# A change to a kernel

A Trainium2 kernel in raw Bass. Each change is traced through the code before it is run; then its result is given, and at the end why.

## The inputs

From the reference program:

~~~python
kernel_name = 'mk_gnn_preln_d2_gnn_r8_d529f2'
~~~

The reference program's inputs, by name, type and shape:

~~~text
x: float32 [6250, 512]
src: int32 [100000]
dst: int32 [100000]
L0_gnn_W: float32 [8, 512, 64]
L0_gnn_att_w: float32 [8, 128]
L1_gnn_norm1_g: float32 [512]
L1_gnn_norm1_b: float32 [512]
L1_gnn_norm2_g: float32 [512]
L1_gnn_norm2_b: float32 [512]
L1_gnn_W_conv: float32 [512, 512]
L1_gnn_b_conv: float32 [512]
L1_gnn_Wq: float32 [512, 512]
L1_gnn_Wk: float32 [512, 512]
L1_gnn_Wv: float32 [512, 512]
L1_gnn_Wo: float32 [512, 512]
L1_gnn_proj: float32 [256, 64]
~~~

## The kernel

This version passes the check below. Parts that the changes do not touch are left out, as marked.

~~~python
from contextlib import ExitStack
import concourse.bass as bass
from concourse import mybir
P = 128
F32 = mybir.dt.float32
BF16 = mybir.dt.bfloat16
I32 = mybir.dt.int32
I16 = mybir.dt.int16
ALU = mybir.AluOpType
ACT = mybir.ActivationFunctionType
AX_X = mybir.AxisListType.X
N = 6250
E = 100000
D = 512
KD = D // P
H, O = 8, 64
TILES = (N + P - 1) // P
# ... lines 18 to 25 left out
COLS = 1024
# ... lines 27 to 38 left out
PAD_SPAN = COLS // 4
assert N <= PAD_MINOR and 2 * (P - 1) + PAD_SPAN <= min(N, 1 << 10) and PAD_COLS <= PAD_SPAN
AD_W = 14 * D
assert EDGE_ROWS * EDGE_COLS == E and 2 * PAD_COLS >= LOT - 1 and 2 * TILES <= P and P * COLS == 1 << ALL_BITS
SB = COLS // P
# ... lines 44 to 46 left out
CHUNKS_B = CHUNK_ROWS * SB
LR = SB // 2
ROWS1 = (CHUNKS_B // 2 + TILES - 1) // LR
LOTS1 = ROWS1 * LR
# ... lines 51 to 65 left out
    def __init__(self, sem, names, first=0):
        self.sem, self.names, self.n = sem, list(names), 0
        self.at = {name: first + i + 1 for i, name in enumerate(self.names)}
        assert len(self.at) == len(self.names)
    def done(self, instruction, name):
        assert self.names[self.n] == name, (self.names[self.n], name)
        self.n += 1
        instruction.then_inc(self.sem, 1)
    def wait(self, engine, name):
        engine.wait_ge(self.sem, self.at[name])
def build(nc, x, src, dst, W0, att_w, norm1_g, norm1_b, norm2_g, norm2_b, W_conv, b_conv, Wq, Wk, Wv, Wo, proj, out):
    with ExitStack() as ctx:
# ... lines 78 to 81 left out
        def sem(name):
            return ctx.enter_context(nc.semaphore(name))
        v, s, g, pet = nc.vector, nc.scalar, nc.gpsimd, nc.tensor
# ... lines 85 to 97 left out
        onehot = sb("onehot", [P, 2, SB, P], F32)
# ... lines 99 to 109 left out
        iota_row = sb("iota_row", [P, P], F32)
        iota_col = sb("iota_col", [P, 1], F32)
        iota_pad = sb("iota_pad", [P, PAD_COLS], F32)
        pad_keys = sb("pad_keys", [P, PAD_SPAN], I32)
        ones = sb("ones", [P, H], F32)
        half = sb("half", [P, 2], F32)
        one_b = sb("one_b", [P, 1], BF16)
        part = sb("part", [P, 4], I32)
        padc = sb("padc", [P, 4], F32)
# ... lines 119 to 133 left out
        ident_b = ident_bf[:, :]
        small = sb("small", [P, 96], F32)
        def part_of(at, width):
            return big[:, at:at + width]
        rows_flat = part_of(0, SB * D)
        rows2_flat = part_of(SB * D, SB // 2 * D)
        ad_flat = part_of(SB * D + SB // 2 * D, AD_W)
        keys_flat = part_of(SB * D + SB // 2 * D + AD_W, 2 * COLS)
# ... lines 142 to 174 left out
        psA = pb("psA", [P, COLS], F32)
        psB = pb("psB", [P, COLS], F32)
        psCD = pb("psCD", [P, 3 * 512], F32)
        psC, psD = psCD[:, 0:COLS], psCD[:, COLS:3 * 512]
        psE = pb("psE", [P, 512], F32)
# ... lines 180 to 210 left out
        for flat, at in spaces.values():
# ... lines 212 to 248 left out
        class Sort:
            def __init__(self, name, bufs, ps, copied, own_stages):
                self.bufs, self.ps, self.copied = bufs, ps, copied
# ... lines 252 to 262 left out
        sortA = Sort("A", keysA, psA[:, :], wk1[:, 0:COLS // 2], sum(range(1, ROW_BITS + 1)))
# ... lines 264 to 271 left out
        assert sum(DENSE_AT.values()) == TILES - 3
# ... lines 273 to 296 left out
        weighted = sem("weighted")
        late_known = sem("late_known")
        late_weighted = sem("late_weighted")
        lot_ps = sem("lot_ps")
        onehot_b = onehot[:, :, :, :].rearrange("p q b n -> p (q b n)").bitcast(BF16)[:, 1::2].rearrange(
# ... lines 302 to 308 stand in the diff
        FREE_CHUNKS = SB * D // ROW_W
        RUN_STEPS, CARRY_STEPS, TOP_STEPS = 4, 6, 7
        MASKS_16 = 32
        head_cols = acc_flat.rearrange("p (t h w) -> p t h w", t=TILES, w=HO)
        class Batch:
# ... lines 314 to 345 left out
        xlast = ad_flat[:, 13 * D:14 * D]
        BLOCK_W = KD * (P + 1)
        h1_near, h1_far = (flat.rearrange("p (q k c) -> p q k c", k=KD, c=P + 1) for flat in (
            rows_flat[:, 4 * D:4 * D + 3 * BLOCK_W], ad_flat[:, 0:3 * BLOCK_W]))
        h1_blocks = [h1_near[:, q, :, :] for q in range(3)] + [h1_far[:, q, :, :] for q in range(KEPT - 3)]
        def gram_ps(k):
            return psB[:, k * (P + 1):(k + 1) * (P + 1)] if k < KD - 1 else psB[:, D:D + P + 1]
        GROUPS = [(0, 2), (2, 8), (8, 16), (16, 24), (24, 32), (32, 40), (40, 45), (45, TILES)]
        def group_of(t):
            return next(n for n, (first, end) in enumerate(GROUPS) if first <= t < end)
# ... lines 356 to 358 left out
        assert TILES == 4 * QUADS + 1
# ... lines 360 to 362 left out
        def load_nodes(sp, b):
            sp.dma_start(nodes_all[:, :, :], slot_nodes[bass.ds(b(2, 0), 2), :].unsqueeze(0)
                         .broadcast_to([P, 2, COLS])).then_inc(rows_loaded, 16)
        def load_masks_of_two(sp, b):
# ... lines 367 to 369 left out
            sp.dma_start(chunk_marks[0:H, :, :, :].rearrange("p k u c -> p (k u c)"),
                         chunk_table[bass.ds(b(1, 0), 2), :, :].rearrange("(o k) u c -> o (k u c)", o=1)
                         .broadcast_to([H, 4 * CH])).then_inc(masks_in, 16)
# ... lines 373 to 419 left out
        def layer0_gpsimd(pool):
            def gather_batch(b, under_sort=False):
                for q in range(2):
# ... lines 423 to 425 left out
                    for a in range(LOTS):
                        pool.wait_ge(lot_ps, b(LB, q * LOTS + a + 1))
                        pool.sem_inc(hold, 1)
                        for u in (2 * a, 2 * a + 1):
                            if under_sort and b.c == 0 and q * SB + u == FREE_CHUNKS:
                                pool.wait_ge(slots_stored, 16 * (1 + H + 2))
                            g.indirect_dma_start(ring[:, b.k, q * SB + u, :], None, feat_table,
                                                 bass.IndirectOffsetOnAxis(ap=idx[:, 2 * b.k + q, u:u + 1], axis=0)).then_inc(rows_arrived[b.k], 16)
            gather_batch(batch(0), True)
            gather_batch(batch(1), True)
            with pool.Fori(1, BATCHES // 2) as i:
                for c in range(2):
# ... lines 438 to 444 stand in the diff
                g.tensor_tensor(row, row, maxd[:, bass.ds(t, 1), :].rearrange("p a h -> p (a h)").unsqueeze(2)
                                .broadcast_to([P, H, O]), ALU.mult).then_inc(x_scaled, 1)
            with pool.Fori(0, TILES) as t:
                scale_sums(t)
            layer1_gpsimd(pool)
        def layer0_scalar(act, link, links, clear_rest):
            def put_indices(minor_t, r, q, signal):
                s.copy(idx[:, q, :], minor_t[:, :, bass.ds(r, 1)].rearrange("p b a -> p (b a)")).then_inc(signal, 1)
            def keep_parts(b):
                act.wait_ge(look_ps, b(2, 2))
                wait_count(act, logit_done, b(1, 0))
                s.copy(parts[:, :, :, :].rearrange("p n c h -> p c n h"),
                       look_ps_of.rearrange("p q b n h -> p (q b) n h")).then_inc(parts_kept, 1)
            def keep_onehot(b, q):
                act.wait_ge(turned_ps, b(2, q + 1))
                s.copy(onehot[:, q, :, :].rearrange("p b n -> p (b n)"), onehot_ps).then_inc(onehot_ready, 1)
# ... lines 461 to 475 left out
            def feed(b, this=None):
# ... lines 477 to 480 left out
                act.sem_inc(hold, 1)
                wait_count(act, weights_turned, b(1, 0))
                s.copy(dst_logit.rearrange("p (c h) -> p c h", h=H), ring[:, b.k, :, ACC_W:ROW_W]).then_inc(dst_kept, 1)
                act.wait_ge(logit_done, b(1, 1))
                s.copy(logit, logit_ps).then_inc(logit_kept, 1)
# ... lines 486 to 502 left out
            s.copy(sorted_nodes, wk1.bitcast(I32)).then_inc(sortB_done, 1)
# ... lines 504 to 510 left out
        def layer0_vector(dve, link, links):
            def make_onehotT(b, q):
# ... lines 513 to 515 left out
                v.tensor_scalar(onehotT[q], nodes_all[:, q, :], iota_col[:, 0:1], None,
                                ALU.is_equal).then_inc(onehotT_ready, 1)
# ... lines 518 to 534 left out
            def carry_runs(b):
# ... lines 536 to 546 left out
                v.tensor_scalar(node_row[0:H, :], iota_row[0:H, :], first_node[:, bass.ds(b(1, 0), 1)], None,
                                ALU.is_equal).then_inc(carry_step, 1)
# ... lines 549 to 621 left out
            dve.sem_inc(lot_added, ADD_CREDIT)
# ... lines 623 to 735 left out
        maxd_flat = maxd[:, :, :].rearrange("p t h -> p (t h)")
# ... lines 737 to 743 left out
        values = keys_flat[:, 0:NT * H * (DH + 1)].rearrange("p (t h d) -> p t h d", t=NT, h=H)
        uk = ad_flat[:, 4 * D:12 * D].rearrange("p (h t m) -> p h t m", h=H, t=NT)
        qfT = ad_flat[:, 4 * D:4 * D + 2 * MT * MAXN].rearrange("p (q t n) -> p q t n", q=2, t=MT)
# ... lines 747 to 754 left out
        dg = small[:, 16:48]
        mxk = small[:, 48:56]
        mxq = small[:, 56:72]
# ... lines 758 to 783 left out
        vecs = alphas[:, :, :].rearrange("p t c -> p (t c)")
        g1c, b1c = vecs[:, 0:KD], vecs[:, 4:4 + KD]
        mean_c, var_c, scale_c, shift_c, sd_c = (vecs[:, 8 + 4 * n:12 + 4 * n] for n in range(5))
        shift_rows, bias_rows = (ad_flat[:, (4 + n) * D:(5 + n) * D] for n in range(2))
        shift_wide = moment_space[:, 0:D].rearrange("p (k m) -> p k m", k=KD)
        y_ps = psB[:, :].rearrange("p (q d) -> p q d", q=2)
        bn1_sd = sem("bn1_sd")
        bn1_step = sem("bn1_step")
        VAR_STEP = 9
        squares_on_diagonal = moment_space[:, 0:D].rearrange("p (k c) -> p k c", k=KD)
# ... lines 794 to 800 stand in the diff
        assert places == [D * n + (6 * D if n >= STEP_AT else 0) for n in range(RING1)] and CHUNK_CYCLE * SB == RING1
        assert places[STEP_AT + SB] == SB * D + SB // 2 * D + AD_W
        class Row:
            def __init__(self, i, c, cycle=CYCLE):
                self.i, self.c, self.q, self.cycle = i, c, c % 2, cycle
            def __call__(self, per, plus):
                return self.c * per + plus if self.i is None else self.i * (self.cycle * per) + (self.c * per + plus)
            def turn(self, per, plus):
                n = self.c // self.cycle
                return n * per + plus if self.i is None else self.i * per + plus
            def ahead(self, n):
# ... lines 812 to 825 stand in the diff
        release = table_rows[0:1, LOTS1:LOTS1 + RELEASES].rearrange("p (r u) -> p r u", u=2)
        place_of_lot = table_rows[32:33, 0:LOTS1].rearrange("p (r b) -> p r b", b=LR)
        quads = table_rows[64:65, 0:LOTS1 // 2]
# ... lines 829 to 859 stand in the diff
                    do(Row(i, c, cycle))
            for c in range(rows // cycle * cycle, rows):
                do(Row(None, c, cycle))
        def load_places(engine, r, first):
            _, at = nc.values_load_multi_w_load_instructions(
                place_of_lot[:, bass.ds(r, 1), first:first + 4].rearrange("p r b -> p (r b)"), engines=[engine.engine], min_val=0,
                max_val=places[-1], skip_runtime_bounds_check_because="the table holds the places of the ring")
            return at
        def load_count(engine, table, r, n, most):
            return engine.value_load(table[:, bass.ds(r, 1), n:n + 1].rearrange("p r u -> p (r u)"), min_val=1, max_val=most)
        idx3 = sem("idx3")
        h_arrived = [sem(f"h_arrived{n}") for n in range(GROUPS1)]
        onehot1_ready = sem("onehot1_ready")
        lot1_ps = sem("lot1_ps")
        lot1_added = sem("lot1_added")
        rowsf = rows_flat
# ... lines 876 to 898 left out
        x1_places = [place[:, n * D:(n + 1) * D] for place, count in
                     ((rows2_flat, 4), (wk_flat, 4), (ad_flat[:, 10 * D:], 4), (keys_flat[:, 2 * D:], 2)) for n in range(count)]
# ... lines 901 to 907 left out
        scale_ps2, shift_ps2 = psB[:, 0:D], psB[:, D:2 * D]
        scale2, shift2, mean2, var2, sd2, g2c, b2c = (vecs[:, 28 + KD * n:28 + KD * (n + 1)] for n in range(7))
        total_rows = [psC[:, n * D:(n + 1) * D] for n in range(2)]
# ... lines 911 to 920 left out
        def layer1_sync(sp):
# ... lines 922 to 925 left out
            sp.dma_start(bias_rows, row_of(b_conv).broadcast_to([P, D])).then_inc(bc_loaded, 16)
# ... lines 927 to 930 left out
            with sp.Fori(0, RELEASES // 2) as i:
                for u in range(2):
                    sp.wait_ge(lot1_ps, load_count(sp, release, i, u, LOTS1 + LOT1_CREDIT))
                    sp.sem_inc(freed, 1)
            sp.wait_ge(lot1_added, ADD1_CREDIT + LOTS1)
# ... lines 936 to 941 left out
            with sp.Fori(0, DENSE_PAIRS - 1) as i:
                for q in range(2):
                    sp.wait_ge(y_ready, i * 2 + (q + 1))
                    sp.dma_start(h_in[:, q, :], h1_table[bass.ds(i * (2 * P) + (2 + q) * P, P), :]).then_inc(hc_in[q], 16)
# ... lines 946 to 958 left out
        def layer1_gpsimd(pool):
# ... lines 960 to 972 left out
            pool.sem_inc(hold, 1)
            def gather_row(r):
# ... lines 975 to 977 left out
                for hf in range(2):
                    if r.i is not None or r.c >= CHUNK_CYCLE:
                        pool.wait_ge(freed, r(2, hf + 1 - GROUPS1))
                    pool.sem_inc(hold, 1)
                    for b in range(4 * hf, 4 * hf + 4):
                        place = places[(r.c * SB + b) % RING1]
                        g.indirect_dma_start(big[:, place:place + D], None, h1_table,
                                             bass.IndirectOffsetOnAxis(ap=idx[:, r.c % CHUNK_CYCLE, b:b + 1], axis=0)).then_inc(
# ... lines 986 to 993 left out
            pool.wait_ge(lot1_added, ADD1_CREDIT + LOTS1)
            g.memset(ysum, 0.0).then_inc(pool_link, 1)
            g.memset(ysum2, 0.0).then_inc(pool_link, 1)
            pool.wait_ge(pool_link, 1 + LR + 2)
# ... lines 998 to 1001 left out
            with pool.Fori(0, DENSE_PAIRS) as i:
                for q in range(2):
                    pool.wait_ge(y_kept, i * 2 + (q + 1))
                    pool.sem_inc(hold, 1)
                    add_y(i * 2 + q, q)
                    pool.wait_ge(y_summed, i * 4 + (2 * q + 2))
                    pool.sem_inc(hold, 1)
# ... lines 1009 to 1015 left out
        def layer1_scalar(act, link, links, put_indices):
# ... lines 1017 to 1022 left out
            def deviations(n):
                first, end = GROUPS[n]
                act.wait_ge(moments, n + 1)
                s.activation(stat[:, 2, first:end], var1[:, first:end], ACT.Sqrt, bias=small[:, 0:1]).then_inc(var1_ready, 1)
# ... lines 1027 to 1074 left out
            s.copy(table_rows[0:1, 0:HALF1], psD[0:1, 0:HALF1])
            PA.done(s.copy(table_rows[0:1, HALF1:LOTS1], psE[0:1, 0:HALF1]), "tiles")
# ... lines 1077 to 1088 left out
            PP.wait(act, f"select{LR - 1}")
            for n, ps in enumerate((psD, psE)):
                ins = s.copy(nodeB[:, n::2, 0:ROWS1].rearrange("p b r -> p r b"),
                             ps[:, 0:LOTS1].rearrange("p (r b) -> p r b", b=LR))
# ... lines 1093 to 1098 left out
            for c in range(CHUNK_CYCLE):
# ... lines 1100 to 1106 left out
            for h in hs:
                SPE.wait(act, f"qfT{h}")
                done(s.copy(qfT[:, h % 2, :, :].rearrange("p t n -> p (t n)"), psC[:, h % 2 * 512:h % 2 * 512 + 512]), f"qfT{h}")
# ... lines 1110 to 1114 left out
            done(s.copy(attnT.rearrange("p k n -> p (k n)"), psA[:, :]), "aT")
            act.wait_ge(bn1_step, VAR_STEP)
            s.activation(sd_c, var_c, ACT.Sqrt, bias=small[:, 0:1]).then_inc(bn1_sd, 1)
            SPE.wait(act, "wo")
            done(s.copy(hattn.rearrange("p t d -> p (t d)"), psA[:, :]), "wo")
            def pass_on(r):
                for u in range(2):
                    act.wait_ge(h_arrived[(2 * r.c + u) % GROUPS1], r.turn(64, 64))
# ... lines 1123 to 1133 stand in the diff
                    act.wait_ge(conv_ps, t - 1)
                s.copy(aggT[:, q, :], psC[:, q * 512:(q + 1) * 512]).then_inc(aggT_ready, 1)
            def keep_y(t, q, first=False):
                act.wait_ge(y_ready, t + 1)
                act.sem_inc(hold, 1)
                if not first:
                    act.wait_ge(y_summed, t * 2 - 2)
                s.activation(ysq[:, q, :], acc[:, bass.ds(t, 1), 0:D].rearrange("p a d -> p (a d)"),
# ... lines 1142 to 1153 left out
            s.activation(sd2, var2, ACT.Sqrt, bias=small[:, 0:1]).then_inc(bn2_sd, 1)
        def layer1_vector(dve, link, links):
# ... lines 1156 to 1184 left out
            def x1_slots(n):
                for t in range(at_slot[0], at_slot[0] + n):
# ... lines 1187 to 1194 left out
                    for g_n, (first, end) in enumerate(GROUPS):
# ... lines 1196 to 1203 left out
            def max_q(h):
                SPE.wait(dve, f"uq{h}")
                m = mxq[:, 2 * h:2 * h + 2]
                done(v.tensor_reduce(m, psA[:, h % 2 * 512:h % 2 * 512 + 512].rearrange("p (t m) -> p t m", t=NT), AX_X, ALU.max),
# ... lines 1208 to 1214 left out
            def keep_kv(h):
                SPE.wait(dve, f"kv{h}")
                done(v.tensor_copy(kvs[:, h, :, :], psD[:, h % 2 * 256:h % 2 * 256 + MT * (DH + 1)]
# ... lines 1218 to 1228 left out
            PD.done(v.tensor_tensor(crossed, first_tile.unsqueeze(2).broadcast_to([P, LR, TILES - 1]),
                                    iota_row[:, 1:TILES].unsqueeze(1).broadcast_to([P, LR, TILES - 1]), ALU.is_lt), "first_tiles")
            link(v.tensor_scalar(first_of_row, iota_col[:, :], float(LR), None, ALU.mult))
            v.memset(fixed[:, 0:P], 1.0)
            v.memset(fixed[:, P:2 * P], -float(P))
            x1_upto(13)
            PP.wait(dve, "ranks")
# ... lines 1236 to 1241 stand in the diff
                ins = v.scalar_tensor_tensor(release[:, :, u], first_tile_ps[:, 1 - u, u:u + half_rows], float(TILES - 1),
                                             lot_numbers[0:1, first:first + LR * half_rows:LR], ALU.min, ALU.add)
            PD.done(ins, "path")
            x1_upto(17)
            SPE.wait(dve, "v1")
            done(v.memset(values, 1.0), "ones")
            SDVE.wait(dve, "ones")
            for t, ps in enumerate((psD, psE)):
                done(v.tensor_copy(values[:, t, :, 0:DH], ps[:, :].rearrange("p (h d) -> p h d", h=H)), f"v{t}")
            x1_upto(21)
            SPE.wait(dve, "diag")
            done(v.tensor_copy(dg, psC[:, 512:544]), "diag")
            done(v.tensor_copy(select_last, ident[:, P - 1:P].broadcast_to([P, P])), "sel")
            done(v.memset(ones_heads, 1.0), "ones_mat")
            PP.wait(dve, "tiles")
            link(v.tensor_copy(lot_tile_cols, cols_ps))
            for n, ps in enumerate((psD, psE)):
                part = slice(n * HALF1, (n + 1) * HALF1)
                ins = v.scalar_tensor_tensor(own_chunk[:, part], lot_numbers[:, part], first_of_row, ps[:, 0:HALF1],
# ... lines 1261 to 1267 left out
            done(v.tensor_reduce(km8[0:H, :], psC[0:H, 0:P], AX_X, ALU.max), "km")
# ... lines 1269 to 1272 left out
            done(v.scalar_tensor_tensor(bias_k.rearrange("p (h t) -> p h t", t=NT),
                                        psC[:, 512:512 + H].unsqueeze(2).broadcast_to([P, H, NT]), -1.0,
# ... lines 1275 to 1282 left out
            PG.wait(dve, f"chosen{LR - 1}")
            at32 = own_chunk[32:33, :]
            third = place_of_lot.rearrange("p r b -> p (r b)")
            assert RING1 == 3 << 3 and all(n * 171 >> 9 == n // 3 for n in range(CHUNK_ROWS))
            link(v.tensor_scalar(third, at32, float(32 * LR), None, ALU.add))
# ... lines 1288 to 1290 left out
            link(v.tensor_scalar(at32, at32, float(32 * LR), None, ALU.add))
            link(v.scalar_tensor_tensor(at32, third, -float(RING1 // 2), at32, ALU.mult, ALU.add))
# ... lines 1293 to 1295 left out
            link(v.tensor_scalar(quad_group, own_chunk[64:65, 1:LOTS1:2], float(64 * LR), None, ALU.add))
# ... lines 1297 to 1311 left out
            for h in hs:
# ... lines 1313 to 1317 left out
                av = psE[:, h % 2 * 256:h % 2 * 256 + NT * (DH + 1)].rearrange("p (t d) -> p t d", t=NT)
# ... lines 1319 to 1323 left out
                done(v.tensor_tensor(attn[:, :, h * DH:(h + 1) * DH], av[:, :, 0:DH],
                                     z.unsqueeze(2).broadcast_to([P, NT, DH]), ALU.mult), f"at{h}")
            dve.wait_ge(grams, TILES)
            step(v.tensor_tensor(squares_on_diagonal[:, 0:KD - 1, :],
                                 psB[:, 0:(KD - 1) * (P + 1)].rearrange("p (k c) -> p k c", c=P + 1)[:, :, 0:P],
                                 ident.unsqueeze(1).broadcast_to([P, KD - 1, P]), ALU.mult), False)
            step(v.tensor_tensor(squares_on_diagonal[:, KD - 1, :], gram_ps(KD - 1)[:, 0:P], ident, ALU.mult), False)
            step(v.tensor_copy(colsum[:, 0:KD - 1],
                               psB[:, 0:(KD - 1) * (P + 1)].rearrange("p (k c) -> p k c", c=P + 1)[:, :, P]), False)
# ... lines 1333 to 1339 left out
            assert k[0] == VAR_STEP
            step(v.memset(ones_mat, 1.0), False)
            link(v.tensor_copy(node_numbers, iota_row[:, :]))
            def make_onehot(r):
                v.tensor_tensor(onehot[:, r.q, :, :], node_numbers.unsqueeze(1).broadcast_to([P, SB, P]),
                                nodeB[:, :, bass.ds(r(1, 0), 1)].broadcast_to([P, SB, P]),
# ... lines 1346 to 1353 stand in the diff
            step(v.tensor_tensor(shift_c, mean_c, scale_c, ALU.mult))
            step(v.tensor_tensor(shift_c, b1c, shift_c, ALU.subtract))
            v.tensor_copy(shift_wide, shift_c.unsqueeze(2).broadcast_to([P, KD, P])).then_inc(bn1_shift, 1)
            dve.wait_ge(bn1_ps, 1)
            step(v.tensor_copy(shift_rows, psD))
            dve.sem_inc(lot1_added, ADD1_CREDIT - 1)
# ... lines 1360 to 1363 left out
            SACT.wait(dve, "wo")
            SPE.wait(dve, "last")
            for t in range(NT):
                done(v.tensor_tensor(hattn[:, t, :], hattn[:, t, :], psE[:, :], ALU.subtract), f"hat{t}")
            SDVE.wait(dve, f"hat{NT - 1}")
# ... lines 1369 to 1378 stand in the diff
                        dve.wait_ge(lot1_ps, r(LR, LOT1_CREDIT))
                        make_onehot(r.ahead(1))
                    dve.wait_ge(lot1_added, r(LR, b + ADD1_CREDIT))
                    dve.wait_ge(lot1_ps, r(LR, b + 1 + LOT1_CREDIT))
                    d = acc[:, bass.ds(tiles[b], 1), 0:D].rearrange("p a d -> p (a d)")
                    v.tensor_tensor(d, d, lot1_sums(r, b), ALU.add).then_inc(lot1_added, 1)
            each_row(dve, ROWS1, CYCLE, add_row)
            dve.wait_ge(lot1_added, ADD1_CREDIT + LOTS1)
            dve.wait_ge(deg_step, DEG_AT["deg"])
            link(v.tensor_scalar(indc, deg_ps, 1.0, None, ALU.min))
            link(v.tensor_scalar(rdeg, deg_ps, 1.0, None, ALU.max))
            link(v.reciprocal(rdeg, rdeg))
            dve.wait_ge(bc_loaded, 16)
            def average(t, q, first=False):
                if not first:
                    dve.wait_ge(aggT_ps, t - 1)
                v.tensor_scalar(aggn[:, q, :], acc[:, bass.ds(t, 1), 0:D].rearrange("p a d -> p (a d)"),
                                rdeg[:, bass.ds(t, 1)], None, ALU.mult).then_inc(aggn_ready, 1)
            def make_y(t, q, loads, first=False):
                y = acc[:, bass.ds(t, 1), 0:D].rearrange("p a d -> p (a d)")
# ... lines 1399 to 1401 left out
                v.scalar_tensor_tensor(y_ps[:, q, :], shift_rows, indc[:, bass.ds(t, 1)], psA[:, q * 512:(q + 1) * 512],
# ... lines 1403 to 1474 left out
        def layer1_tensor(pe):
            done = SPE.done
            pe.sem_inc(lot1_ps, LOT1_CREDIT)
# ... lines 1478 to 1505 left out
            def select(b):
                PG.wait(pe, f"chosen{b}")
                if b == 0:
                    PA.wait(pe, "tiles")
                for n, ps in enumerate((psD, psE)):
                    ins = pet.matmul(ps[:, 0:LOTS1], node_rows[:, (2 * b + n) * P:(2 * b + n + 1) * P], chosen[b % 2],
                                     start=(b == 0), stop=False)
                if b == LR - 1:
                    for n, ps in enumerate((psD, psE)):
                        ins = pet.matmul(ps[:, 0:LOTS1], fixed[0:TILES - 1, P:2 * P], beyond[:, :],
# ... lines 1516 to 1518 left out
            for k in range(KD):
                for t in range(NT):
                    ins = pet.transpose(psC[:, k * MAXN + t * P:k * MAXN + (t + 1) * P], hA[:, t, k * P:(k + 1) * P], ident)
# ... lines 1522 to 1526 left out
            for w, ps, name in ((Wq_s, psA, "qT"), (Wk_s, psC, "kT")):
                for j in range(KD):
                    for k in range(KD):
                        ins = pet.matmul(ps[:, j * MAXN:(j + 1) * MAXN], w[:, k, j * P:(j + 1) * P], hT[:, k, :],
                                         start=(k == 0), stop=(k == KD - 1))
                done(ins, name)
            for t, ps in enumerate((psD, psE)):
                if t == 1:
                    PD.wait(pe, "path")
                for k in range(KD):
                    ins = pet.matmul(ps[:, :], hT[:, k, t * P:(t + 1) * P], Wv_s[:, k, :], start=(k == 0), stop=(k == KD - 1))
# ... lines 1538 to 1540 left out
            for t in range(MT):
                ins = pet.transpose(psA[:, t * P:(t + 1) * P], proj_s[:, t, :, :].rearrange("p u d -> p (u d)"), ident)
            done(ins, "projT")
            SACT.wait(pe, "sq")
            for n in range(2):
                for j in range(KD):
                    for t in range(NT):
                        c = 512 + n * 16 + 4 * j + t
                        at = j * MAXN + t * P
                        ins = pet.matmul(psC[:, c:c + 3:2], (q_squares, k_squares)[n][:, at:at + P], half[:, :],
                                         start=True, stop=True)
            done(ins, "diag")
            SDVE.wait(pe, "v1")
# ... lines 1554 to 1561 stand in the diff
            features(kT, 0, "uk")
            features(kT, 1, "uk")
            for t in range(5, 8):
                gram(t)
            for h in range(2, H):
                SACT.wait(pe, f"uk{h - 2}")
# ... lines 1568 to 1577 left out
            done(pet.transpose(psC[0:H, 0:P], mxk, ident), "kmT")
            gram(15)
            SDVE.wait(pe, "kmd")
            done(pet.matmul(psC[:, 512:512 + H], ones_heads[0:H, :], kmd[0:H, :], start=True, stop=True), "kmB")
            for t in range(16, 24):
                gram(t)
                if t < 16 + LR:
# ... lines 1585 to 1590 left out
            def turn_q(h):
# ... lines 1592 to 1594 left out
                for mt in range(MT):
                    for t in range(NT):
                        c = h % 2 * 512 + mt * MAXN + t * P
                        ins = pet.transpose(psC[:, c:c + P], qf[:, h % 2, t, mt * P:(mt + 1) * P], ident)
                done(ins, f"qfT{h}")
            turn_q(0)
            for h in hs:
# ... lines 1602 to 1608 left out
                for t in range(NT):
                    c = h % 2 * 256 + t * (DH + 1)
                    for mt in range(MT):
                        ins = pet.matmul(psE[:, c:c + DH + 1], qfT[:, h % 2, mt, t * P:(t + 1) * P], kvs[:, h, mt, :],
# ... lines 1613 to 1622 left out
            for k in range(KD):
                for t in range(NT):
                    ins = pet.transpose(psA[:, k * MAXN + t * P:k * MAXN + (t + 1) * P], attn[:, t, k * P:(k + 1) * P], ident)
# ... lines 1626 to 1628 left out
            for t in range(NT):
                for k in range(KD):
                    ins = pet.matmul(psA[:, t * 512:(t + 1) * 512], attnT[:, k, t * P:(t + 1) * P], Wo_s[:, k, :],
                                     start=(k == 0), stop=(k == KD - 1))
            done(ins, "wo")
            pe.wait_ge(bn1_shift, 1)
            pe.wait_ge(Wc_loaded, 16)
            for k in range(KD):
                ins = pet.matmul(psD, shift_wide[:, k, :], Wc_s[:, k, :], start=(k == 0), stop=(k == KD - 1))
# ... lines 1638 to 1651 stand in the diff
                        pe.wait_ge(arrived, load_count(pe, needed_by_quad, r(1, 0), b // 2, 2 * CHUNK_ROWS))
                    pe.wait_ge(lot1_added, r(LR, b + ADD1_CREDIT - SUMS1 + 1))
                    pair = big[:, bass.ds(at[b], 2 * D)]
                    pet.matmul(lot1_sums(r, b), onehot[:, r.q, 2 * b, :], pair[:, 0:D], start=True, stop=False)
# ... lines 1656 to 1671 stand in the diff
                if not first:
                    pe.wait_ge(aggT_ready, t - 1)
                for k in range(KD):
                    ins = pet.transpose(psC[:, q * 512 + k * P:q * 512 + (k + 1) * P], aggn[:, q, k * P:(k + 1) * P], ident)
                ins.then_inc(aggT_ps, 1)
            def convolve(t, q, first=False):
# ... lines 1678 to 1680 left out
                for k in range(KD):
                    ins = pet.matmul(psA[:, q * 512:(q + 1) * 512], aggT[:, q, k * P:(k + 1) * P], Wc_s[:, k, :],
# ... lines 1683 to 1702 left out
            for n, row in enumerate((scale_ps2, shift_ps2)):
# ... lines 1704 to 1707 left out
        def _(sp):
# ... lines 1709 to 1729 left out
            with sp.Fori(0, DENSE_PAIRS) as i:
                for q in range(2):
                    sp.wait_ge(feat_ready, i * 2 + (q + 1))
                    sp.dma_start(feat_table[bass.ds(i * (2 * P) + q * P, P), :], fbuf[:, q, :]).then_inc(feat_stored[q], 16)
# ... lines 1734 to 1746 left out
        def _(pool):
# ... lines 1748 to 1759 left out
            const(g.iota(iota_pad[:, :], [[1, PAD_COLS]], base=0, channel_multiplier=0,
                         allow_small_or_imprecise_dtypes=True))
            const(g.iota(pad_keys[:, :].bitcast(F32), [[1, PAD_SPAN]], base=0, channel_multiplier=0,
                         allow_small_or_imprecise_dtypes=True))
# ... lines 1764 to 1773 left out
        def _(act):
            links = [0]
            def link(ins):
                links[0] += 1
                ins.then_inc(act_link, 1)
                act.wait_ge(act_link, links[0])
# ... lines 1780 to 1786 left out
            def statistics(n, first, end):
# ... lines 1788 to 1796 left out
                else:
                    sum_squares_of(t, ACT.Square, 2, bias=stat[:, 1, t:t + 1])
                    if t == end - 1:
                        act.wait_ge(act_link, links[0])
                        s.activation(stat[:, 3, first:end], stat[:, 2, first:end], ACT.Sqrt, scale=1.0 / D,
                                     bias=small[:, 0:1]).then_inc(var_ready, 1)
# ... lines 1803 to 1820 left out
            def make_h(t, q):
# ... lines 1822 to 1824 left out
                s.activation(hbuf[:, q, :], acc[:, bass.ds(t, 1), 0:D].rearrange("p a d -> p (a d)"), ACT.Relu,
                             scale=stat[:, 3, bass.ds(t, 1)], bias=stat[:, 1, bass.ds(t, 1)]).then_inc(h_ready, 1)
            def copy_hT(t, q, first=False):
# ... lines 1828 to 1830 left out
                s.copy(hTbuf[:, q, :], psC[:, 0:D]).then_inc(hT_ready, 1)
            def copy_feat(t, q, stores):
                act.wait_ge(feat_ps, t + 1)
                s.copy(alphas[:, bass.ds(t, 1), :], psE[:, 0:2 * H].rearrange("p (a c) -> p a c", a=1)).then_inc(alphas_kept, 1)
                act.wait_ge(alphas_kept, t + 1)
                if stores is not None:
                    act.wait_ge(feat_stored[q], stores * 16)
                    act.sem_inc(hold, 1)
                s.copy(fbuf[:, q, ACC_W:ROW_W], alphas[:, bass.ds(t, 1), H:2 * H].rearrange("p a c -> p (a c)"))
                s.copy(fbuf[:, q, 0:ACC_W].rearrange("p (h w) -> p h w", w=HO)[:, :, 0:O],
                       psB[:, q * D:(q + 1) * D].rearrange("p (h o) -> p h o", h=H)).then_inc(feat_ready, 1)
            def copy_half(srt, n):
# ... lines 1843 to 1845 left out
                s.copy(srt.copied.rearrange("p (n h) -> p n h", h=h),
                       srt.ps.rearrange("p (n two h) -> p n two h", two=2, h=h)[:, :, 0, :]).then_inc(srt.step, 1)
# ... lines 1848 to 1855 left out
            s.copy(Wa[:, :, :].rearrange("p k c -> p (k c)"), psA[:, 512:512 + KD * 2 * H]).then_inc(Wa_step, 1)
# ... lines 1857 to 1883 left out
        def _(dve):
            links = [0]
            def link(ins):
                links[0] += 1
                ins.then_inc(dve_link, 1)
                dve.wait_ge(dve_link, links[0])
# ... lines 1890 to 1892 left out
            v.tensor_copy(ident_b, ident).then_inc(dve_link, 1)
# ... lines 1894 to 1928 left out
            def mark_tiles(high, low, turn):
                if turn > 1:
                    dve.wait_ge(ends_crossed, turn - 1)
                for field, marked, width in ((high, high_marks, TILE_HIGH), (low, low_marks, TILE_LOW)):
                    for a in range(width):
                        v.tensor_scalar(marked[:, :, a, :], field.rearrange("p (n c) -> p n c", c=TOGETHER), float(a), None,
                                        ALU.is_equal).then_inc(ends_marked, 1)
# ... lines 1936 to 2036 left out
            def slot_fields_of_sources(sorted_keys, other, minor_t, tile_t, within):
# ... lines 2038 to 2070 left out
                v.tensor_copy(row0, psB[0:1, 0:P:2]).then_inc(nodes_out, 1)
# ... lines 2072 to 2118 left out
            for q in range(2):
                v.tensor_scalar(onehotT[q], nodes_all[:, q, :], iota_col[:, 0:1], None, ALU.is_equal).then_inc(onehotT_ready, 1)
# ... lines 2121 to 2123 left out
        def _(pe):
# ... lines 2125 to 2165 left out
            pe.sem_inc(lot_ps, RING_CREDIT)
# ... lines 2167 to 2197 left out
            def turn_fields(srt, turn):
# ... lines 2199 to 2204 left out
                if turn == 1:
                    pe.wait_ge(row_end, 1)
                    pe.wait_ge(feat_ready, TILES)
                    pet.matmul(psE[:, 0:1], shift_down, segment[:, COLS - 1:COLS], start=True, stop=True).then_inc(row_joined, 1)
# ... lines 2209 to 2212 left out
            pet.matmul(psE[0:H, P:P + P // 2], ones[0:1, :], count[0:1, :, 0], start=True, stop=True).then_inc(nodes_spread, 1)
# ... lines 2214 to 2232 left out
~~~

## The check

Each version is built for the chip and then run in the instruction-level simulator with its race detector on. The run must end, and the outputs must be finite and agree with the reference within bounds. A version can fail by a data race, a semaphore race, a deadlock, NaN or inf, wrong values, a read of memory that it has not written, or a refusal by the build. The simulator fills memory that was never written with NaN and refuses most reads of bytes that still belong to an earlier tile.

## Change 1, to the kernel above

~~~diff
--- before.py
+++ after.py
@@ -302,7 +302,7 @@
             "p (q b n) -> p q b n", q=2, b=SB)
         lot_added = sem("lot_added")
         ADD_CREDIT = 2
-        LOT1_CREDIT, SUMS1 = 4, 6
+        LOT1_CREDIT, SUMS1 = 4, 5
         ADD1_CREDIT = SUMS1
         RING_CREDIT = 2 * LB
         OWN = LB - 2
@@ -438,7 +438,7 @@
                     gather_batch(Batch(i, c))
             gather_batch(batch(BATCHES - 1))
             pool.wait_ge(lot_ps, RING_CREDIT + LB * (BATCHES - 1))
-            PG.done(g.iota(lot_numbers, [[1, LOTS1]], base=0, channel_multiplier=0, allow_small_or_imprecise_dtypes=True), "iota")
+            PG.done(g.iota(path_numbers, [[1, PATH]], base=0, channel_multiplier=0, allow_small_or_imprecise_dtypes=True), "iota")
             pool.wait_ge(den_ready, 1)
             def scale_sums(t):
                 row = head_cols[:, bass.ds(t, 1), :, 0:O].rearrange("p a h o -> p (a h) o")
@@ -794,7 +794,7 @@
         bn1_shift = sem("bn1_shift")
         bn1_ps = sem("bn1_ps")
         acc_cleared = sem("acc_cleared")
-        RING1, CYCLE, CHUNK_CYCLE = 24, 6, 3
+        RING1, CYCLE, CHUNK_CYCLE = 24, 10, 3
         GROUPS1 = RING1 // 4
         STEP_AT = SB + SB // 2
         places = list(range(0, SB * D + SB // 2 * D, D)) + [SB * D + SB // 2 * D + 6 * D + n * D for n in range(SB + 4)]
@@ -812,14 +812,13 @@
                 return Row(self.i, self.c + n, self.cycle)
         assert CYCLE * LR % SUMS1 == 0 and CYCLE % 2 == 0
         def lot1_sums(r, b):
-            return (psA[:, 0:D], psA[:, D:2 * D], psB[:, 0:D], psB[:, D:2 * D], psD, psE[:, :])[(r.c * LR + b) % SUMS1]
-        BLOCKS1 = -(-LOTS1 // P)
-        counts_ps = psC[:, 0:LR]
+            return (psA[:, 0:D], psA[:, D:2 * D], psC[:, 0:D], psD, psE[:, :])[(r.c * LR + b) % SUMS1]
+        PATH = P * LR
+        row_counts_ps = [psB[:, u * D:(u + 1) * D] for u in range(2)]
         node_numbers = psC[:, D:D + P]
-        countsT_ps = psC[:, 0:D].bitcast(BF16)
-        deg_ps = psC[:, D - P // 2:D - P // 2 + TILES]
-        counts = vecs[:, 256:].bitcast(BF16)[:, 0:LOTS1]
-        countsT = ad_flat[:, 8 * D:9 * D].bitcast(BF16)
+        deg_ps = psC[:, 0:TILES]
+        row_counts = ad_flat[:, 8 * D:9 * D].bitcast(BF16)
+        one_column = pad_keys[:, 0:P].bitcast(BF16)
         HALF1 = LOTS1 // 2
         table_rows = tables[:, :, :, :].rearrange("p n a r -> p (n a r)")
         RELEASES = 2 * CHUNK_ROWS - GROUPS1
@@ -829,31 +828,29 @@
         needed_by_quad = quads.rearrange("p (r u) -> p r u", u=2)
         quad_group = table_rows[64:65, LOTS1 // 2:LOTS1]
         first_tile, first_tile_i = small[:, 80:80 + LR], small[:, 80 + SB:80 + SB + LR].bitcast(I32)
-        lot_tile_cols, rank, first_of_row = small[:, 72:72 + BLOCKS1], small[0:TILES - 1, 79:80], padc[:, 3:4]
-        lot_numbers = keys_flat[:, 1040:1040 + LOTS1]
+        lot_tile_cols, rank, first_of_row = small[:, 72:72 + LR], small[0:TILES - 1, 79:80], padc[:, 3:4]
+        path_numbers = keys_flat[:, 1040:1040 + PATH]
+        lot_numbers = path_numbers[:, 0:LOTS1]
         own_chunk = look_f32[:, 0:LOTS1]
         chosen = (oh_flat[:, 1024:1024 + LOTS1], lot_numbers)
         node_rows = rows2_flat[:, 2 * D:4 * D]
         crossed = rows2_flat[:, 384:384 + LR * (TILES - 1)].rearrange("p (b t) -> p b t", t=TILES - 1)
         fixed = rows2_flat[:, 256:384].bitcast(BF16)
-        beyond = rows_flat[0:TILES - 1, 3600:3600 + HALF1].bitcast(BF16)
+        beyond, beyond_back = (rows_flat[0:TILES - 1, at:at + width // 2].bitcast(BF16)
+                               for at, width in ((3600, LOTS1), (3600 + HALF1, PATH)))
         second_part = ad_flat[32:33, 12 * D:12 * D + HALF1].bitcast(BF16)
         ranks_ps = psE[0:TILES - 1, 511:512]
         first_tile_ps = psE[0:1, 0:2 * P].rearrange("p (u r) -> p u r", u=2)
-        cols_ps = psD[:, HALF1:HALF1 + BLOCKS1]
+        cols_ps = psD[:, HALF1:HALF1 + LR]
         PD = Steps(row_end, ["first_tiles", "path", "own", "chunks"], 1)
         PP = Steps(row_joined, ["ranks", "tiles"] + [f"select{b}" for b in range(LR)], 1)
         PA = Steps(var_ready, ["nodes", "tiles", "slots"], len(STAT_GROUPS))
         PG = Steps(pool_link, ["iota"] + [f"chosen{b}" for b in range(LR)])
         arrived, freed = sem("arrived"), sem("freed")
-        tile_marks = maxd_flat[:, P:].bitcast(BF16)[:, 0:BLOCKS1 * TILES].rearrange("p (k t) -> p k t", t=TILES)
-        def count_blocks():
-            return [(k, min(P, LOTS1 - k * P)) for k in range(BLOCKS1)]
-        counted1 = sem("counted1")
-        counts_kept = sem("counts_kept")
+        tile_marks = maxd_flat[:, P:].bitcast(BF16)[:, 0:LR * TILES].rearrange("p (b t) -> p b t", t=TILES)
         deg_step = sem("deg_step")
-        DEG_AT = {name: n + 1 for n, name in enumerate(["tile_marks", "countsT_ps", "countsT",
-                                                        "countsT_last", "deg"])}
+        rows_counted = sem("rows_counted")
+        DEG_AT = {name: n + 1 for n, name in enumerate(["tile_marks", "row_counts", "deg"])}
         def each_row(engine, rows, cycle, do):
             with engine.Fori(0, rows // cycle) as i:
                 for c in range(cycle):
@@ -1123,11 +1120,8 @@
                     act.sem_inc(arrived, 1)
                 put_indices(minorB, r(1, CHUNK_CYCLE), r.c % CHUNK_CYCLE, idx3)
             each_row(act, CHUNK_ROWS, CHUNK_CYCLE, pass_on)
-            act.wait_ge(deg_step, DEG_AT["countsT_ps"])
-            s.copy(countsT[:, 0:(BLOCKS1 - 1) * P], countsT_ps[:, 0:(BLOCKS1 - 1) * P]).then_inc(deg_step, 1)
-            left = count_blocks()[-1][1]
-            s.copy(countsT[0:left, (BLOCKS1 - 1) * P:BLOCKS1 * P],
-                             countsT_ps[0:left, (BLOCKS1 - 1) * P:BLOCKS1 * P]).then_inc(deg_step, 1)
+            act.wait_ge(rows_counted, 1)
+            s.copy(row_counts, psB[:, :]).then_inc(deg_step, 1)
             def turn_out(t, q, first=False):
                 act.wait_ge(aggT_ps, t + 1)
                 if not first:
@@ -1236,6 +1230,7 @@
             PG.wait(dve, "iota")
             link(v.tensor_scalar(rank, ranks_ps, iota_col[0:TILES - 1, :], 1.0, ALU.add, ALU.add))
             v.tensor_scalar(beyond, lot_numbers[0:TILES - 1, :], rank, None, ALU.is_ge)
+            v.tensor_scalar(beyond_back, path_numbers[0:TILES - 1, ::-1], rank, None, ALU.is_ge)
             half_rows = RELEASES // 2
             for u in range(2):
                 first = 2 * (u + 1) + LOT1_CREDIT
@@ -1346,8 +1341,10 @@
                                 ALU.is_equal).then_inc(onehot1_ready, 1)
             SPE.wait(dve, "aT")
             make_onehot(Row(None, 0))
-            v.tensor_tensor(tile_marks, iota_row[:, 0:TILES].unsqueeze(1).broadcast_to([P, BLOCKS1, TILES]),
-                            lot_tile_cols.unsqueeze(2).broadcast_to([P, BLOCKS1, TILES]), ALU.is_equal).then_inc(deg_step, 1)
+            link(v.memset(one_column, 0.0))
+            v.memset(one_column[:, P - 1:P], 1.0)
+            v.tensor_tensor(tile_marks, iota_row[:, 0:TILES].unsqueeze(1).broadcast_to([P, LR, TILES]),
+                            lot_tile_cols.unsqueeze(2).broadcast_to([P, LR, TILES]), ALU.is_equal).then_inc(deg_step, 1)
             dve.wait_ge(bn1_sd, 1)
             step(v.reciprocal(sd_c, sd_c))
             step(v.tensor_tensor(scale_c, g1c, sd_c, ALU.mult))
@@ -1369,10 +1366,7 @@
             dve.wait_ge(acc_cleared, 2)
             dve.sem_inc(lot1_added, 1)
             PA.wait(dve, "tiles")
-            dve.sem_inc(counts_kept, 1)
             def add_row(r):
-                dve.wait_ge(counted1, r(1, 1))
-                v.tensor_copy(counts[:, bass.ds(r(LR, 0), LR)], counts_ps).then_inc(counts_kept, 1)
                 tiles = load_tiles(dve, tile_of_pair, r(1, 0))
                 for b in range(LR):
                     if b == 1:
@@ -1554,8 +1548,8 @@
             PD.wait(pe, "path")
             for n, ps in enumerate((psD, psE)):
                 pet.matmul(ps[:, 0:HALF1], fixed[0:TILES - 1, 0:P], beyond[:, n * HALF1:(n + 1) * HALF1], start=True, stop=True)
-            for k, n in count_blocks():
-                ins = pet.matmul(cols_ps[0:n, k:k + 1], beyond[:, k * P:k * P + n], fixed[0:TILES - 1, 0:1], start=True, stop=True)
+            for b in range(LR):
+                ins = pet.matmul(cols_ps[:, b:b + 1], beyond_back[:, LR - 1 - b:PATH:LR], fixed[0:TILES - 1, 0:1], start=True, stop=True)
             PP.done(ins, "tiles")
             for t in range(2, 5):
                 gram(t)
@@ -1638,14 +1632,13 @@
             ins.then_inc(bn1_ps, 1)
             SACT.wait(pe, "wo")
             done(pet.matmul(psE[:, :], select_last, hattn[:, NT - 1, :], start=True, stop=True), "last")
+            def count_row(column, q, start=False, stop=False):
+                for u in range(2):
+                    ins = pet.matmul(row_counts_ps[u], column, onehot_b[:, q, u * LR:(u + 1) * LR, :], start=start, stop=stop)
+                return ins
             def sum_row(r):
                 pe.wait_ge(onehot1_ready, r(1, 1))
-                pe.wait_ge(counts_kept, r(1, 1))
-                for b in range(LR):
-                    for u in range(2):
-                        ins = pet.matmul(counts_ps[:, b:b + 1], onehot_b[:, r.q, 2 * b + u, :], one_b[:, :],
-                                         start=(u == 0), stop=(u == 1))
-                ins.then_inc(counted1, 1)
+                count_row(one_column[:, bass.ds(r(1, 0), P)], r.q)
                 at = load_places(pe, r(1, 0), 0)
                 for b in range(LR):
                     if b % 2 == 0:
@@ -1656,16 +1649,15 @@
                     pet.matmul(lot1_sums(r, b), onehot[:, r.q, 2 * b + 1, :], pair[:, D:2 * D],
                                start=False, stop=True).then_inc(lot1_ps, 1)
             pe.wait_ge(deg_step, DEG_AT["tile_marks"])
+            pe.wait_ge(onehot1_ready, 1)
+            count_row(one_column[:, P:2 * P], 0, start=True)
             each_row(pe, ROWS1, CYCLE, sum_row)
-            pe.wait_ge(counts_kept, 1 + ROWS1)
-            assert BLOCKS1 * P <= 2 * (D - P // 2)
-            for k, n in count_blocks():
-                ins = pet.transpose(countsT_ps[0:n, k * P:(k + 1) * P], counts[:, k * P:k * P + n], ident_b)
-            ins.then_inc(deg_step, 1)
-            pe.wait_ge(deg_step, DEG_AT["countsT_last"])
-            for k, n in count_blocks():
-                ins = pet.matmul(deg_ps, countsT[0:n, k * P:(k + 1) * P], tile_marks[0:n, k, :], start=(k == 0),
-                                 stop=(k == BLOCKS1 - 1))
+            count_row(one_column[:, P:2 * P], 0, stop=True).then_inc(rows_counted, 1)
+            pe.wait_ge(deg_step, DEG_AT["row_counts"])
+            pe.wait_ge(lot1_added, ADD1_CREDIT + LOTS1)
+            for b in range(SB):
+                ins = pet.matmul(deg_ps, row_counts[:, b * P:(b + 1) * P], tile_marks[:, b // 2, :], start=(b == 0),
+                                 stop=(b == SB - 1))
             ins.then_inc(deg_step, 1)
             def turn(t, q, first=False):
                 pe.wait_ge(aggn_ready, t + 1)
~~~

### Trace

1. Hunks in order.
- SUMS1 goes 6 to 5, and ADD1_CREDIT follows it.
- The iota now fills `path_numbers`, PATH wide, in `keys_flat`.
- CYCLE goes 6 to 10.
- `lot1_sums` drops both banks of psB and takes psC[:, 0:D]. `row_counts_ps` takes psB. `deg_ps` moves to psC[:, 0:TILES]. `row_counts` is put in `ad_flat`, and `one_column` in `pad_keys`.
- `lot_tile_cols`, `beyond_back`, `cols_ps` and `tile_marks` become LR wide. Semaphores `counted1` and `counts_kept` go; `rows_counted` comes; `DEG_AT` shrinks to three names.
- ACT copies psB once, into `row_counts`.
- DVE writes `beyond_back` and `one_column`; the per-row counts copy goes.
- PE makes `cols_ps` by LR matmuls, adds `count_row`, and has a new ending.

2. Sums ring. LR = SB//2 = 4 with SB = 1024//128 = 8. CYCLE*LR = 40, 40 % 5 = 0, and 10 is even, so the assert holds. Lot 0 waits `lot1_added` >= 1 and lot 3 waits >= 4, which is met by the credit of ADD1_CREDIT - 1 = 4. That credit follows `step(v.tensor_copy(shift_rows, psD))`, so psD (index 3) has been read. Lot 4 (psE) waits >= 5, so it needs the last credit, after `acc_cleared` and the steps before it. Is the new psC bank 0 free for lot 2? Its last printed reader is the ACT copy of qfT, and PE has passed `SACT.wait(pe, "wo")`, a later ACT step. `node_numbers` is in psC's second bank, so DVE reading it does not meet PE's writes to bank 0.

3. psB. Could `count_row(..., start=True)` overwrite Gram sums still being read? DVE's reads of psB precede the steps leading to VAR_STEP; ACT waits `bn1_step` at VAR_STEP, `bn1_sd` follows, then `bn1_shift`, and PE runs `pe.wait_ge(bn1_shift, 1)`. That chain closes it. The two count groups have a bank each; `start=True` comes once per bank, and the PSUM page of the Trainium skill says first_mm clears the bits only of its own bank. Accumulation across rows is sound.

4. Space and indices of the new names. `path_numbers` ends at 1040 + 512 = 1552 of 2048, after `values` ends at 2*8*65 = 1040. For LOTS1 = 440, `beyond_back` ends at 3600 + 220 + 256 = 4076 of 4096; `h1_near` ends at 2048 + 3*516 = 3596. `one_column` is 256 bf16 wide, so a slice r:r+128 fits for r < 128. Earlier users of `pad_keys` are mostly left out.

5. Meaning of the counts. A slice starting at r has its one at column 127 - r, so row r's counts land in partition 127 - r. `beyond_back` column n holds number 511 - n; taken as LR-1-b::LR, output m refers to number 4*(127 - m) + b. Partition 127 - r therefore gives lot 4r + b, which agrees. Chunk s uses `tile_marks[:, s // 2, :]`, also right. Each count is at most 128, exact in bf16. An odd bf16 start is legal, since alignment is to element size.

6. Visibility of `one_column`. The first memset is waited by `link`; the second and `tile_marks` follow on DVE, and `deg_step` comes with the last of them. The PSUM page gives a strict queue, and by the VectorE page the next op starts after the pipe empties, so PE's wait on `tile_marks` covers all three. `beyond_back` precedes `PD.done(ins, "path")` likewise.

7. Removed waits. `counted1` and `counts_kept` protected `counts_ps` and `counts`, both gone. No remaining printed line names them.

8. `onehot`, which `count_row` reads, is double buffered by q. The opening zero matmul reads q = 0 after `onehot1_ready` >= 1, holding row 0. DVE rewrites q = 0 for row 2 during row 1, after `dve.wait_ge(lot1_ps, r(LR, LOT1_CREDIT))`, i.e. all lots of row 0. PE matmuls complete in program order, so the opening read and row 0's `count_row` are finished. A middle row is the same.

9. The closing read: `count_row(one_column[:, P:2 * P], 0, stop=True)` after the loop, again with q = 0. Which onehot does DVE write last? `add_row` has `if b == 1:` directly followed by the wait and `make_onehot(r.ahead(1))`; the line numbers adjoin and no guard stands between. So the last row R-1 makes a onehot for row R, into buffer R % 2.

10. Parity of R = ROWS1. ROWS1 = (CHUNKS_B//2 + TILES - 1)//LR = (4*CHUNK_ROWS + 48)//4 = CHUNK_ROWS + 12, TILES being 49. The line of CHUNK_ROWS is left out. 100000 edges in rows of 8*128 = 1024 need 97.7, so at least 98; with 98, ROWS1 = 110 and the extra onehot goes to buffer 0, the one being read. An odd CHUNK_ROWS would send it to buffer 1.

11. Does anything order the two? In row 109 DVE waits `lot1_ps` for lots up to 435, adds lot 436, then writes onehot[:, 0] for row 110. PE's last wait, for b = 3, is `lot1_added` >= 436 + 3 + 5 - 5 + 1 = 440; less the credit of 5, that is 435 adds, lots 0 to 434. The write comes after lot 436's add, so PE does not wait for it. PE's `onehot1_ready` wait in row 109 is 110, met by row 109's own onehot; row 110's would be count 111, which no wait asks for before the closing matmul. In the other direction, DVE's wait before the write covers only lots before row 109, not the closing matmul. A PE read and a DVE write of onehot[:, 0] are thus unordered. The stationary column is zero, so values are unaffected, but the accesses still conflict.

12. The ending. `row_counts` waits `rows_counted`; `deg_ps` overwrites psC bank 0 only after `lot1_added` reaches ADD1_CREDIT + LOTS1. `deg` is waited by DVE before `rdeg`, and later transposes into psC wait `aggn_ready`, after that. These hold.

13. Weighing: ring, counts, spaces and the degree chain hold. The closing zero matmul reads onehot buffer 0 while DVE's surplus `make_onehot` for row 110 writes it, with no semaphore between them. This rests on CHUNK_ROWS being even, 98 being the natural value. The forecast is a data race reported on `onehot`.

Verdict before the run: it fails with a data race (chance of passing: 12 in 100).

### Result

The version failed with a data race.

~~~text
RaceCondition: Single-core race (core 0)
WRITE(onehot) without proper synchronization with prior op READ(onehot) which is PE instruction #6435, but this WRITE is only synchronized with PE instructions through #6428.
Prior Instruction I-10057 :  PE Matmult out=[dt.float32@psB_set:[[1024, 128], [1, 512]]] in=[dt.bfloat16@onehot_set+1:[[4096, 128], [2, 512]], dt.bfloat16@pad_keys_set+128:[[512, 128], [1, 128]]] start_tensor_calc=False stop_tensor_calc=True tile_size=(128, 128) tile_position=(0, 0) 
Current Instruction I-6047 : DVE TensorTensor out=[dt.float32@onehot_set:[[2048, 128], [1, 1024]]] in=[dt.float32@psCD_set+512:[[1536, 128], [0, 8], [1, 128]], dt.bfloat16@nodeB_set:R[DVE_tmp_6052][[1024, 128], [128, 8], [0, 128]]] op=AluOpType.is_equal  update:S[onehot1_ready]++1
Prior Instruction Traceback:
  File 
~~~

## Trying a fix

Step 11 found it: PE #6435 is the closing `count_row`, I-6047 the surplus `make_onehot`; PE is ordered only through #6428. The closing read must take the last row's buffer, `(ROWS1 - 1) % 2`, which the surplus write avoids, so no wait is needed.

~~~diff
--- before.py
+++ after.py
@@ -1653,5 +1653,5 @@
             count_row(one_column[:, P:2 * P], 0, start=True)
             each_row(pe, ROWS1, CYCLE, sum_row)
-            count_row(one_column[:, P:2 * P], 0, stop=True).then_inc(rows_counted, 1)
+            count_row(one_column[:, P:2 * P], (ROWS1 - 1) % 2, stop=True).then_inc(rows_counted, 1)
             pe.wait_ge(deg_step, DEG_AT["row_counts"])
             pe.wait_ge(lot1_added, ADD1_CREDIT + LOTS1)
~~~

PE has already waited for the last row's onehot, and the surplus onehot goes to the other buffer, whose earlier readers are covered by DVE's `lot1_ps` wait. The zero column still adds nothing. The remaining risk is a left-out write that reuses `onehot` after `lot1_added` reaches its total, or a fault in the ending that the race hid. The printed degree chain appears ordered, so a pass is likely. Chance of passing: 82 in 100.

The patched version failed with a data race.

~~~text
RaceCondition: Single-core race (core 0)
WRITE(onehot) without proper synchronization with prior op READ(onehot) which is PE instruction #6435, but this WRITE is only synchronized with PE instructions through #6434.
Prior Instruction I-10057 :  PE Matmult out=[dt.float32@psB_set:[[1024, 128], [1, 512]]] in=[dt.bfloat16@onehot_set+2049:[[4096, 128], [2, 512]], dt.bfloat16@pad_keys_set+128:[[512, 128], [1, 128]]] start_tensor_calc=False stop_tensor_calc=True tile_size=(128, 128) tile_position=(0, 0) 
Current Instruction I-1376 :  PL Memset wait:S[lot1_added]>=445 out=[dt.float32@onehot_set+1024:[[2048, 128], [1, 512]]] mode=Const constant=0  update:S[pool_link]++1
~~~

### A second try, on top of the first

The first race is gone; the first patch fell short, since moving the closing read to the second `onehot` buffer exposed another reuse. #6435 now reads from bf16 offset 2049, F32 element 1024 on; Pool's memset I-1376, likely `ysum`, writes 512 elements from there. It waits only `lot1_added` >= 445, ADD1_CREDIT + LOTS1 = 5 + 440, and is ordered through PE #6434. That total proves the last lot's matmuls done, but change 1 put the closing `count_row` after them. Pool must also wait for the count chain. `deg_step` at "deg" is raised by PE after its closing reads and the last reads of `row_counts`. SP starts from the same total, so its later loads, whose places are left out, likely need the same wait.

~~~diff
--- before.py
+++ after.py
@@ -931,4 +931,5 @@
                     sp.sem_inc(freed, 1)
             sp.wait_ge(lot1_added, ADD1_CREDIT + LOTS1)
+            sp.wait_ge(deg_step, DEG_AT["deg"])
             for q in range(2):
                 sp.dma_start(h_in[:, q, :], h1_table[q * P:(q + 1) * P, :]).then_inc(hc_in[q], 16)
@@ -990,4 +991,5 @@
                 gather_row(Row(None, c, CHUNK_CYCLE))
             pool.wait_ge(lot1_added, ADD1_CREDIT + LOTS1)
+            pool.wait_ge(deg_step, DEG_AT["deg"])
             g.memset(ysum, 0.0).then_inc(pool_link, 1)
             g.memset(ysum2, 0.0).then_inc(pool_link, 1)
~~~

Both memsets and SP's later loads now follow every count read, while DVE already waits for "deg" and ACT for `rows_counted`. No cycle shows: the degree chain needs only PE, ACT and DVE once all lots are added. The three increments of `deg_step` are ordered one after another, so the count is unambiguous. What remains is a fault in the left-out dense code or wrong counts, both less likely than a pass. Chance of passing: 85 in 100.

The patched version passed the check.

The run confirms, for the simulator, not a chip, that the two hunks with the first try's buffer close both races. The SP hunk guesses at left-out loads; no run tested it alone. For `onehot` alone `rows_counted` would do by the code (not run): waiting for "deg" also holds Pool's memsets and SP's later loads until the degree chain is done. The first try's "no wait is needed" holds only against DVE's surplus write.

## Why change 1 failed

The check's rule decides both races: an unordered read and write of the same bytes fail, even where the product is zero.

The surplus onehot stands in the passing kernel too. There PE read the rows' onehots only inside rows, and never after the loop. PE queued those reads no later than the row's last lot matmul, so the `lot1_ps` waits covered them for DVE, and the full `lot1_added` total covered them for Pool.

The second race shows the same rule at a total: a wait covers only what PE queued before the increments behind it, so a read added after the last lot needs a signal that comes after it.

By the code the stationary column is zero and the onehot is finite 0 or 1 on either side of the surplus write. Pool's memset writes 0.0, also finite, so the sums should be unchanged on the chip (inferred, not run).

On a chip. Only the checker objects to this; by the code and the pages no harm to the result on a chip follows (not run).

The trace in hindsight. Steps 9 to 11 decided the first race. Step 11 leaves out one wait: "covers only lots before row 109" holds for the wait at b = 1 (440), but the b = 0 wait for 441 also covers lot 436. Step 6 leans on "the next op starts after the pipe empties", but the VectorE page calls that gap no data-visibility fence and says an op that is not held starts earlier. Step 10 guessed CHUNK_ROWS from the edge count; the first message confirms buffer 0, and the second message's 445 gives 440 lots, so 110 rows. Step 1 is wrong that `beyond_back` becomes LR wide: it is new and PATH wide, as step 4 uses it. Step 12 checks the ending's own chain, but not what Pool and SP start at the `lot1_added` total. That the patched version passes settles, for the simulator, the doubts over the sums ring, the counts layout and the early users of `pad_keys`, whose lines are partly left out.

To carry over. When a matmul that reads a double-buffered operand is added after a loop, check whether the producer's run-ahead fill in the last trip writes that buffer, whether another engine reuses either buffer once the loop's total is reached, and whether any wait orders each write and the read, even if the product is zero.
